# Conditioned sequence network of two attention and two state-space layers

A Trainium2 kernel in raw Bass, and a series of changes to it. Each change is traced through the code, then its result is given.

The kernel runs eight batches, in pairs with one slot `s` per batch, through attention layers 0 and 3 and state-space layers 1 and 2. Each compute engine has its own instruction stream built from Python generators: `scan` advances one of 32 units at a time, and `beside` places ticks of attention, preparation (`before`) and output (`after`) work between units. Preparation projects into the PSUM banks `pb`, forms dt and splits the B and C rows into three bfloat16 parts in `bc_parts[s]`. The scan broadcasts those rows through `b_bank` and `c_bank`, rotates small sets of slots for rows, decays and states, and sums products into `y_banks`. Counted semaphores, with thresholds built from the batch or layer-pass index and the unit index, order all engines and DMAs.

## The inputs

The reference program's inputs, by name, type and shape:

~~~text
x: float32 [8, 512, 256]
cond_2048: float32 [8, 512]
itok_S_0_1023: int32 [512]
mask_BxS_ik0: int32 [8, 512]
mask_BxSx1_fk1: float32 [8, 512, 1]
L0_cond_norm_scale: float32 [256]
L0_cond_norm_bias: float32 [256]
L0_cond_Wq: float32 [256, 256]
L0_cond_bq: float32 [256]
L0_cond_Wk: float32 [256, 256]
L0_cond_bk: float32 [256]
L0_cond_Wv: float32 [256, 256]
L0_cond_bv: float32 [256]
L0_cond_film_emb_W: float32 [512, 512]
L0_cond_film_emb_b: float32 [512]
L0_cond_film_norm_scale: float32 [256]
L0_cond_film_norm_bias: float32 [256]
L0_cond_film_out_W: float32 [256, 256]
L0_cond_film_out_b: float32 [256]
L1_cond_ln_g: float32 [256]
L1_cond_ln_b: float32 [256]
L1_cond_ada_w: float32 [768, 512]
L1_cond_ada_b: float32 [768]
L1_cond_in_proj_w: float32 [1024, 256]
L1_cond_conv_w: float32 [512, 4]
L1_cond_conv_b: float32 [512]
L1_cond_x_proj_w: float32 [96, 512]
L1_cond_dt_proj_w: float32 [512, 64]
L1_cond_dt_proj_b: float32 [512]
L1_cond_A_log: float32 [512, 16]
L1_cond_D_param: float32 [512]
L1_cond_out_proj_w: float32 [256, 512]
L2_cond_W_ada: float32 [512, 768]
L2_cond_b_ada: float32 [768]
L2_cond_gamma: float32 [256]
L2_cond_beta: float32 [256]
L2_cond_W_in: float32 [256, 1024]
L2_cond_conv_w: float32 [512, 1, 4]
L2_cond_conv_b: float32 [512]
L2_cond_W_xp: float32 [512, 96]
L2_cond_W_dt: float32 [64, 512]
L2_cond_b_dt: float32 [512]
L2_cond_A_log: float32 [512, 16]
L2_cond_D_param: float32 [512]
L2_cond_W_out: float32 [512, 256]
L3_cond_ln_w: float32 [256]
L3_cond_ln_b: float32 [256]
L3_cond_Wq: float32 [256, 256]
L3_cond_bq: float32 [256]
L3_cond_Wk: float32 [256, 256]
L3_cond_bk: float32 [256]
L3_cond_Wv: float32 [256, 256]
L3_cond_bv: float32 [256]
L3_cond_W_emb: float32 [512, 512]
L3_cond_b_emb: float32 [512]
L3_cond_ln2_w: float32 [256]
L3_cond_ln2_b: float32 [256]
L3_cond_W_out: float32 [256, 256]
L3_cond_b_out: float32 [256]
~~~

## The kernel

This version passes the check below. Parts that the changes do not touch are left out, as marked.

~~~python
from contextlib import ExitStack
import concourse.bass as bass
from concourse import mybir
P = 128
B, T, D = 8, 512, 256
TT, DC = T // P, D // P
DI, CH, N = 512, 4, 16
DTR, TAPS = 64, 4
E = 512
EC = E // P
NB = 2 * N
EPS = 1e-5
MASKED = -1e30
HEADS = (16, 8)
ATT, SSM = (0, 3), (1, 2)
HALVES = 2
HC = CH // HALVES
UNITS = HALVES * N
STATES, DECAYS, B_ROWS, C_ROWS = 4, 2, 3, 2
ALU = mybir.AluOpType
ACT = mybir.ActivationFunctionType
AX = mybir.AxisListType.X
F32, BF16, I32 = mybir.dt.float32, mybir.dt.bfloat16, mybir.dt.int32
ATT_PACK = (("wq", DC * D), ("wk", DC * D), ("wv", DC * D), ("wo", DC * D), ("bk", DC),
            ("norm_g", DC), ("norm_b", DC), ("film_g", DC), ("film_b", DC), ("emb_b", 2 * DC), ("heads", P))
SSM_PACK = (("w_in", DC * 2 * DI), ("w_x", CH * (DTR + NB)), ("w_dt", DI), ("w_out", CH * D),
            ("conv_w", CH * TAPS), ("conv_b", CH), ("dt_b", CH), ("a_log", CH * N), ("d_skip", CH),
            ("norm_g", DC), ("norm_b", DC), ("ada_b", 3 * DC))
CONST_PACK = (("ident", P), ("token", TT), ("cond", EC * B), ("keep3", B * TT), ("ones", P))
def columns(pack):
    at, out = 0, {}
    for name, n in pack:
        out[name] = (at, at + n)
        at += n
    return out, at
MOD_AT = {0: 0, 3: 2 * DC + TT, 1: 4 * DC + 2 * TT, 2: 6 * DC + 2 * TT}
MOD_PICK = 8 * DC + 2 * TT
MODS = MOD_PICK + 1
GATES_AT = 64
ATT_STAGES = dict(lead=4, norm=3, root=2, xn=2, turn=3, xnT=2, k=4, kmax=3, kexp=3, q=4, qmax=3, v=4, vkeep=3, kT=3,
                  knat=2, qT=3, qTs=2, mix=3, att=2, y=3, ynorm=3, yroot=2, yn=2, yturn=3, hidden=3, act=2, out=4, res=2)
PREP_STAGES = dict(norm=3, root=2, xn=2, turn=5, xnT=2, in01=5, in23=5, z01=5, z23=5, u01=3, u23=4, x=6, parts=5,
                   dt01=3, dt23=4, soft=6, dt=5, dtu=5)
POST_STAGES = dict(skip=3, out=6, gate=3, gather=6, res=2)
ATT_TICKS, PREP_TICKS, POST_TICKS = (sum(d.values()) for d in (ATT_STAGES, PREP_STAGES, POST_STAGES))
ATT_LINKS, PREP_LINKS, POST_LINKS = 11, 12, 1
PAIRS = B // 2
def beside(units, work, ticks):
    done = 0
    for k, _ in enumerate(units):
        while done < ticks * (k + 1) // UNITS:
            next(work, None)
            done += 1
    for _ in work:
        pass
def one_after_another(*parts):
    for part in parts:
        yield from part
def together(a, a_ticks, b, b_ticks):
    ticks, done = max(a_ticks, b_ticks), [0, 0]
    for k in range(ticks):
        for n, (chain, own) in enumerate(((a, a_ticks), (b, b_ticks))):
            while done[n] < own * (k + 1) // ticks:
                next(chain, None)
                done[n] += 1
        yield
    for _ in one_after_another(a, b):
        pass
def run_batches(eng, att, prep, post, scan):
    both = max(ATT_TICKS, PREP_TICKS)
    def mid(p, s, more):
        after, ticks = prep(2 + 4 * p + s, 2, s, 2 * p + s), PREP_TICKS
        if more:
            after, ticks = together(after, PREP_TICKS, att(2 + 4 * p + s, 0, s, 2 * p + 2 + s), ATT_TICKS), both
        return one_after_another(post(4 * p + s, 1, s, 2 * p + s), after), POST_TICKS + ticks
    def end(p, s, more):
        after, ticks = att(2 + 4 * p + (2 if more else 0) + s, 3, s, 2 * p + s), ATT_TICKS
        if more:
            after, ticks = together(after, ATT_TICKS, prep(4 + 4 * p + s, 1, s, 2 * p + 2 + s), PREP_TICKS), both
        return one_after_another(post(4 * p + 2 + s, 2, s, 2 * p + s), after), POST_TICKS + ticks
# ... lines 81 to 94 left out
def rest(ticks):
    for _ in range(ticks):
        yield
def paced(ticks, count, steps):
    passed = 0
    for n, _ in enumerate(steps):
        while passed < min(ticks - 1, ticks * (n + 1) // count):
            passed += 1
            yield
    assert n + 1 == count, (n, count)
    yield from rest(ticks - passed)
def bass_cond_seq(nc, x, out, mask_cols, mask_rows0, mask_rows3, order, const_pack, sel, att_packs, ssm_packs,
                  film_w, ada_w, att_rows, gate_rows):
    ctx = ExitStack()
    with ctx:
        def sb(name, shape, dt=F32):
            return ctx.enter_context(nc.sbuf_tensor(name, shape, dt))
        def sem(name):
            return ctx.enter_context(nc.semaphore(name))
        bank = [ctx.enter_context(nc.psum_tensor(f"bank{k}", [P, 512], F32)) for k in range(8)]
# ... lines 115 to 123 left out
        def aw(layer, name):
            return att_sb[layer][:, catt[name][0]:catt[name][1]]
        def sw(layer, name):
            return ssm_sb[layer][:, cssm[name][0]:cssm[name][1]]
        def cw(name):
            return const_sb[:, cconst[name][0]:cconst[name][1]]
# ... lines 130 to 170 left out
        q = xn
        knat = kexp[:].rearrange("p c (t d) -> p (c t) d", d=D)
        qT = xnT
        att = sb("att", [P, DC, P])
        conv_in = sb("conv_in", [P, CH * (T + TAPS - 1)])
        xpad = conv_in[:].rearrange("p (c t) -> p c t", c=CH)
        dtr, bc_rest = conv_in[0:DTR, 0:T], conv_in[DTR:DTR + NB, T:2 * T]
        bc_mid = conv_in[DTR:DTR + NB, 2 * T:2 * T + T // 2].bitcast(BF16)
        order_i = kexp[:, 0, :].bitcast(I32)
        mask_i = kexp[:, 1, 0:B * TT].bitcast(I32)
        gate_bias = state[0:B, 0, 0, :].rearrange("p (l d) -> p l d", d=D)
        silu_c = xnT[:, 0, 0:EC * B].rearrange("p (k b) -> p k b", k=EC)
        mod_raw = xnT[:, 1, 0:3 * DC * B].rearrange("p (m b) -> p m b", b=B)
        flat = kept[:].rearrange("p s c t -> p (s c t)")
        film_sb = {0: flat[:, 0:EC * 2 * D], 3: flat[:, EC * 2 * D:EC * 4 * D]}
        ada_sb = {1: flat[:, EC * 4 * D:EC * 7 * D], 2: flat[:, EC * 7 * D:EC * 10 * D]}
        film_sb, ada_sb = ({n: w.rearrange("p (k n) -> p k n", k=EC) for n, w in d.items()} for d in (film_sb, ada_sb))
        s_const, s_att_w, s_ssm_w, s_cond_w, s_rows = (sem(n) for n in (
            "const_loaded", "att_weights_loaded", "ssm_weights_loaded", "cond_weights_loaded", "rows_loaded"))
        s_silu_t, s_silu, s_cond_pe, s_gate_nat, s_links, s_neg_a, s_setup, s_zero = (sem(n) for n in (
            "cond_tanh", "cond_silu", "mod_product", "gate_rows_ready", "setup_links", "neg_a_exp", "setup_done",
            "zeroed"))
        s_x, s_mrow3, s_xfree, s_m3free, s_out_ready, *s_out = (sem(n) for n in (
            "x_loaded", "mask3_loaded", "x_next_free", "mask3_free", "x_out_ready", "x_out_stored0", "x_out_stored1"))
        a_links, a_mod, a_var, a_rstd, a_xn, a_xT, a_xnT, a_xb, a_mask, a_k, a_q, a_v, a_kshift, a_kexp, a_kn, a_kT, \
            a_knat, a_qsub, a_qexp, a_qn, a_qT, a_qTs, a_vs, a_att, a_atts, a_y, a_yT, a_hid, a_act, a_o, a_done = (
                sem("a_" + n) for n in (
                    "links", "mod_ready", "variance", "rstd", "xn_ready", "xn_turned", "xnT_ready", "x_biased",
                    "mask_row", "k_product", "q_product", "v_product", "kshift", "k_exp", "k_normed", "k_turned",
                    "k_natural", "q_shifted", "q_exp", "q_normed", "q_turned", "qT_ready", "v_ready", "att_product",
# ... lines 201 to 212 left out
        def wait_back(eng, sem_, si, k, slots, each=1):
            lag = slots if k >= slots else k + UNITS - max(j for j in range(UNITS) if j % slots == k)
            if not (isinstance(si, int) and si * UNITS + k < lag):
                eng.wait_ge(sem_, (si * UNITS + k + 1 - lag) * each)
        block = ctx.enter_context(nc.Block())
        @block.sync
        def _(sp):
            def load(b, s):
                sp.dma_start(x_next[s][:], x[b].rearrange("(t p) d -> p t d", p=P)).then_inc(s_x, 16)
                sp.dma_start(mrow_i, mask_rows0[bass.ds(b, 1), :]).then_inc(s_x, 16)
            def load_mask3(b):
                sp.dma_start(mrow3, mask_rows3[bass.ds(b, 1), :]).then_inc(s_mrow3, 16)
            def store(b, s):
                sp.wait_ge(s_out_ready, b + 1)
                sp.dma_start(out[b].rearrange("(t p) d -> p t d", p=P), x_res[s][:]).then_inc(s_out[s], 16)
            sp.dma_start(const_sb[:], const_pack).then_inc(s_const, 16)
            sp.dma_start(mask_i, mask_cols).then_inc(s_const, 16)
            sp.dma_start(order_i, order.partition_broadcast(P)).then_inc(s_out[0], 16)
            sp.dma_start(sel_sb[:], sel).then_inc(s_out[1], 16)
            sp.dma_start(film_sb[0], film_w[0].rearrange("(k p) n -> p k n", p=P)).then_inc(s_cond_w, 16)
            sp.dma_start(ada_sb[1], ada_w[1].rearrange("(k p) n -> p k n", p=P)).then_inc(s_cond_w, 16)
            load(0, 0)
            load_mask3(0)
            sp.dma_start(att_sb[0][:], att_packs[0]).then_inc(s_att_w, 16)
            sp.dma_start(ssm_sb[1][:], ssm_packs[1]).then_inc(s_ssm_w, 16)
            sp.wait_ge(a_mask, 1)
            load(1, 1)
            with sp.Fori(0, PAIRS - 1) as p:
                for s in range(2):
                    sp.wait_ge(s_xfree, 2 * p + 1 + s)
                    load(2 * p + 2 + s, s)
                for s in range(2):
                    sp.wait_ge(s_m3free, 2 * p + 1 + s)
                    load_mask3(2 * p + 1 + s)
                    store(2 * p + s, s)
            sp.wait_ge(s_m3free, B - 1)
            load_mask3(B - 1)
            store(B - 2, 0)
            store(B - 1, 1)
            for s in range(2):
                sp.wait_ge(s_out[s], 16 * (PAIRS + 1))
        @block.gpsimd
        def _(pool):
            pool.memset(neg_half[:], -0.5).then_inc(s_zero, 1)
            pool.memset(decay[:, :, :, 0:1], 0.0).then_inc(s_zero, 1)
            pool.wait_ge(s_zero, 2)
            pool.wait_ge(s_setup, 1)
            def root(norm, var, done, k):
                pool.wait_ge(var, k)
                pool.tensor_tensor(norm["rstd"][:, :, 0], norm["var_eps"][:, :, 0], neg_half[:], ALU.pow).then_inc(done, 1)
            def mod_cols(b, at, n):
                return mod_all[:, bass.ds(b, 1), at:at + n].rearrange("p b m -> p (b m)")
            def attention(ai, layer, s, b):
                src = x_next[s] if layer == 0 else x_res[s]
                if not (isinstance(ai, int) and ai == 0):
                    pool.wait_ge(a_done, ai)
                pool.tensor_copy(mod_att[:], mod_cols(b, MOD_AT[layer], 2 * DC + TT)).then_inc(a_mod, 1)
                yield from rest(ATT_STAGES["lead"] + ATT_STAGES["norm"])
                root(att_norm, a_var, a_rstd, 2 * ai + 1)
                yield from rest(ATT_STAGES["root"] + ATT_STAGES["xn"])
                pool.wait_ge(a_xn, 2 * ai * TT + TT)
                layer_at = ATT.index(layer)
                pool.tensor_tensor(src[:], src[:], out_bias[:, layer_at:layer_at + 1, :].broadcast_to([P, TT, D]),
# ... lines 276 to 282 left out
            def before(pi, layer, s, b):
                yield from rest(PREP_STAGES["norm"])
                pool.wait_ge(p_var, pi + 1)
                pool.tensor_copy(mod_prep[:], mod_cols(b, MOD_AT[layer], 2 * DC)).then_inc(p_mod, 1)
                pool.memset(xpad[:, :, 0:TAPS - 1], 0.0).then_inc(p_pad, 1)
                root(prep_norm, p_var, p_rstd, pi + 1)
                for stage in ("root", "xn", "turn", "xnT", "in01", "in23", "z01", "z23", "u01", "u23", "x", "parts",
                              "dt01", "dt23", "soft"):
                    yield from rest(PREP_STAGES[stage])
                pool.wait_ge(p_ln, pi + 1)
                for h in range(HALVES):
                    c = slice(h * HC, (h + 1) * HC)
                    pool.tensor_tensor(dt[s][:, c], dt[s][:, c], dtu[s][:, c], ALU.add).then_inc(p_dt, 1)
                    yield from rest(PREP_STAGES["dt" if h == 0 else "dtu"] // 2)
                    pool.wait_ge(p_dt, pi * HALVES + h + 1)
                    pool.wait_ge(p_u, pi * CH + CH)
                    pool.tensor_tensor(dtu[s][:, c], dt[s][:, c], u[s][:, c], ALU.mult).then_inc(p_dtu, 1)
                    yield from rest((PREP_STAGES["dt" if h == 0 else "dtu"] + 1) // 2)
            def after(qi, layer, s, b):
                pool.tensor_copy(gate_pick[:], mod_cols(b, MOD_PICK, 1)).then_inc(o_pick, 1)
                yield from rest(POST_TICKS)
            def scan(si, layer, s):
                def inject(k):
                    c = slice(k // N * HC, k // N * HC + HC)
                    pool.wait_ge(m_brow, si * UNITS + k + 1)
                    wait_back(pool, m_sum, si, k, STATES)
                    pool.tensor_tensor(state[:, k % STATES], dtu[s][:, c],
                                       b_rows[:, k % B_ROWS:k % B_ROWS + 1, :].broadcast_to([P, HC, T]),
                                       ALU.mult).then_inc(m_inject, 1)
                pool.wait_ge(p_dtu, (si + 1) * HALVES)
                inject(0)
                inject(1)
                for k in range(UNITS):
                    if k + 2 < UNITS:
                        inject(k + 2)
                    if k == N + 3:
                        pool.wait_ge(m_skip, si * HALVES + 1)
                        pool.tensor_tensor(u[s][:, 0:HC], u[s][:, 0:HC], zh[s][:, 0:HC], ALU.mult).then_inc(m_half0, 1)
                    yield
            run_batches(pool, attention, before, after, scan)
        @block.scalar
        def _(act):
            act.dma_start(film_sb[3], film_w[3].rearrange("(k p) n -> p k n", p=P)).then_inc(s_cond_w, 16)
            act.dma_start(ada_sb[2], ada_w[2].rearrange("(k p) n -> p k n", p=P)).then_inc(s_cond_w, 16)
            for n, layer in enumerate(ATT):
                for r in range(2):
                    act.dma_start(qv_bias[layer][:, r * D:(r + 1) * D], att_rows[layer][r].unsqueeze(0)).then_inc(s_rows, 16)
                act.dma_start(out_bias[:, n], att_rows[layer][2].partition_broadcast(P)).then_inc(s_rows, 16)
            for n in range(2):
                act.dma_start(gate_bias[:, n], gate_rows[n].partition_broadcast(B)).then_inc(s_rows, 16)
            act.dma_start(att_sb[3][:], att_packs[3]).then_inc(s_att_w, 16)
            act.dma_start(ssm_sb[2][:], ssm_packs[2]).then_inc(s_ssm_w, 16)
# ... lines 335 to 340 left out
            def attention(ai, layer, s, b):
                for stage in ("lead", "norm", "root", "xn", "turn"):
                    yield from rest(ATT_STAGES[stage])
                for c in range(DC):
                    act.wait_ge(a_xT, ai * DC + c + 1)
                    act.activation(xnT[:, c, :], pa[c][:], ACT.Identity, scale=aw(layer, "norm_g")[:, c:c + 1],
                                   bias=aw(layer, "norm_b")[:, c:c + 1]).then_inc(a_xnT, 1)
                for stage in ("xnT", "k", "kmax"):
                    yield from rest(ATT_STAGES[stage])
# ... lines 350 to 383 left out
            def before(pi, layer, s, b):
# ... lines 385 to 387 left out
                for c in range(DC):
                    act.wait_ge(p_xT, pi * DC + c + 1)
                    act.activation(prep_xnT[s][:, c, :], pb[c][:], ACT.Identity, scale=mod_prep[:, c:c + 1],
                                   bias=mod_prep[:, DC + c:DC + c + 1]).then_inc(p_xnT, 1)
                yield from rest(PREP_STAGES["xnT"])
                for stage, first in (("in01", 0), ("in23", 2)):
                    yield from rest(PREP_STAGES[stage])
                    for c in range(2):
                        act.wait_ge(p_in, pi * 2 * CH + first + c + 1)
                        act.activation(xpad[:, first + c, TAPS - 1:], pb[c][:], ACT.Copy).then_inc(p_xpad, 1)
                def half_z(c):
                    act.wait_ge(p_in, pi * 2 * CH + (CH + 2 if c < 2 else 2 * CH))
                    act.activation(zh[s][:, c, :], pb[c % 2][:], ACT.Copy, scale=0.5)
                    act.activation(zt[s][:, c, :], pb[c % 2][:], ACT.Tanh, scale=0.5).then_inc(p_z, 1)
                def tanh_u(c):
                    act.wait_ge(p_conv, pi * CH + c + 1)
                    act.activation(dt[s][:, c, :], u[s][:, c, :], ACT.Tanh).then_inc(p_ut, 1)
                for stage, first in (("z01", 0), ("z23", 2)):
                    yield from rest(PREP_STAGES[stage])
                    half_z(first)
                    half_z(first + 1)
                    tanh_u(first)
                    tanh_u(first + 1)
                yield from rest(PREP_STAGES["u01"] + PREP_STAGES["u23"])
                yield from rest(PREP_STAGES["x"])
                act.wait_ge(p_x, pi + 1)
                act.activation(dtr, pb[0][0:DTR, :], ACT.Copy).then_inc(p_dtr, 1)
                yield from rest(PREP_STAGES["parts"])
                act.wait_ge(p_sz, pi + 1)
                for stage, first in (("dt01", 0), ("dt23", 2)):
                    yield from rest(PREP_STAGES[stage])
                    for c in range(first, first + 2):
                        bias = sw(layer, "dt_b")[:, c:c + 1]
                        act.wait_ge(p_dtp, pi * CH + c + 1)
                        act.activation(dt[s][:, c, :], pb[(c + 1) % 2][:], ACT.Abs, bias=bias)
                        act.activation(dtu[s][:, c, :], pb[(c + 1) % 2][:], ACT.Relu, bias=bias).then_inc(p_abs, 1)
                act.wait_ge(p_abs, pi * CH + CH)
                act.activation(dt[s], dt[s], ACT.Exp, scale=-1.0).then_inc(p_exp, 1)
                act.wait_ge(p_exp, pi + 1)
                act.activation(dt[s], dt[s], ACT.Ln, bias=1.0).then_inc(p_ln, 1)
                for stage in ("soft", "dt", "dtu"):
                    yield from rest(PREP_STAGES[stage])
            def after(qi, layer, s, b):
                act.wait_ge(m_decay, (qi + 1) * UNITS * HC)
                act.wait_ge(o_pick, qi + 1)
                act.activation(gate_row[s], gate_nat[:, layer - 1, :], ACT.Copy, scale=gate_pick[on_gates, :]).then_inc(o_row, 1)
                yield from rest(POST_STAGES["skip"])
                act.wait_ge(o_gps, qi + 1)
                act.activation(gate[s], pb[0][:, 0:D], ACT.Copy).then_inc(o_gate, 1)
                yield from rest(POST_TICKS - POST_STAGES["skip"])
            def scan(si, layer, s):
                def copy_b(k):
                    act.wait_ge(m_bps, si * UNITS + k + 1)
                    wait_back(act, m_inject, si, k, B_ROWS)
                    act.activation(b_rows[:, k % B_ROWS, :], b_bank[:], ACT.Copy).then_inc(m_brow, 1)
                def copy_c(k):
                    act.wait_ge(m_cps, si * UNITS + k + 1)
                    wait_back(act, m_prod, si, k, C_ROWS)
                    act.activation(c_rows[:, k % C_ROWS, :], c_bank[:], ACT.Copy).then_inc(m_crow, 1)
                def decays(k):
                    if k % N == 0:
                        act.wait_ge(p_dt, si * HALVES + k // N + 1)
                    wait_back(act, m_scan, si, k, DECAYS)
                    for c in range(HC):
                        at = (k // N * HC + c) * N + k % N
                        act.activation(decay[:, k % DECAYS, c, 1:], dt[s][:, k // N * HC + c, 1:], ACT.Exp,
                                       scale=neg_a[layer][:, at:at + 1]).then_inc(m_decay, 1)
                copy_b(0)
                copy_b(1)
                decays(0)
                copy_c(0)
                copy_b(2)
                decays(1)
                for k in range(UNITS):
                    if k + 1 < UNITS:
                        copy_c(k + 1)
                    if k + 3 < UNITS:
                        copy_b(k + 3)
                    if k + 2 < UNITS:
                        decays(k + 2)
                    yield
            run_batches(act, attention, before, after, scan)
        @block.vector
        def _(dve):
            pro = [0]
            def setup_link(ins):
                pro[0] += 1
                ins.then_inc(s_links, 1)
                dve.wait_ge(s_links, pro[0])
            dve.wait_ge(s_const, 32)
            for s in range(2):
                dve.wait_ge(s_out[s], 16)
            dve.wait_ge(s_silu_t, 1)
            flat_c = silu_c.rearrange("p k b -> p (k b)")
            setup_link(dve.scalar_tensor_tensor(flat_c, flat_c, 1.0, cw("cond"), ALU.add, ALU.mult))
            dve.tensor_scalar(flat_c, flat_c, 0.5, None, ALU.mult).then_inc(s_silu, 1)
            keep0, keep3 = (mod_all[:, :, MOD_AT[n] + 2 * DC:MOD_AT[n] + 2 * DC + TT] for n in ATT)
            setup_link(dve.tensor_scalar(keep0, mask_i.rearrange("p (b t) -> p b t", t=TT), 1.0, None, ALU.is_equal))
# ... lines 486 to 521 left out
            for n in range(2):
                dve.wait_ge(s_cond_pe, 5 + n)
                dve.tensor_tensor(gate_nat[:, n, :], bank[4 + n][0:B, 0:D], gate_bias[:, n, :], ALU.add).then_inc(s_gate_nat, 1)
            dve.wait_ge(s_gate_nat, 2)
            dve.wait_ge(s_zero, 2)
# ... lines 527 to 529 left out
            def moments(norm, src, var, link):
                stats, mv, var_eps = norm["stats"], norm["mv"], norm["var_eps"]
                for t in range(TT):
                    ins = dve.bn_stats(stats[:, t, :], src(t))
                link(ins)
                dve.tensor_copy(var_eps[:, :, 0], stats[:, :, 2])
                for t in range(TT):
                    ins = dve.bn_aggr(mv[:, t, :], stats[:, t, :])
                link(ins)
                dve.tensor_scalar(var_eps[:, :, 0], mv[:, :, 1], EPS, None, ALU.add).then_inc(var, 1)
            def normed(norm, src, dst, root, k, done):
                dve.wait_ge(root, k)
                for t in range(TT):
                    dve.tensor_scalar(dst[:, t, :], src(t), norm["mv"][:, t, 0:1], norm["rstd"][:, t, 0:1], ALU.subtract,
                                      ALU.mult).then_inc(done, 1)
            def chain(sem_, base, length):
                count = [0]
                def link(ins):
                    count[0] += 1
                    ins.then_inc(sem_, 1)
                    dve.wait_ge(sem_, base * length + count[0])
                return link, count
            def halves(tile, h):
                return tile[:, 2 * h:2 * h + 2, :]
            def by_token(b):
                return b[:].rearrange("p (t d) -> p t d", d=D)
            def attention(ai, layer, s, b):
# ... lines 557 to 617 left out
                for c in range(DC):
                    dve.wait_ge(a_hid, ai * DC + c + 1)
                    dve.scalar_tensor_tensor(xnT[:, c, :], qT[:, c, :], 1.0, kexp[:, c, :], ALU.add,
                                             ALU.mult).then_inc(a_act, 1)
                yield from rest(ATT_STAGES["act"] + ATT_STAGES["out"])
                dve.wait_ge(a_xb, ai + 1)
# ... lines 624 to 632 left out
            def before(pi, layer, s, b):
# ... lines 634 to 657 left out
                for first, stage in ((0, "u01"), (2, "u23")):
                    for c in range(first, first + 2):
                        dve.wait_ge(p_ut, pi * CH + c + 1)
                        dve.scalar_tensor_tensor(u[s][:, c, :], dt[s][:, c, :], 1.0, u[s][:, c, :], ALU.add,
                                                 ALU.mult).then_inc(p_u, 1)
                    yield from rest(PREP_STAGES[stage])
                dve.wait_ge(p_z, pi * CH + CH)
                dve.scalar_tensor_tensor(zh[s], zt[s], 1.0, zh[s], ALU.add, ALU.mult).then_inc(p_sz, 1)
                yield from rest(PREP_STAGES["x"])
                parts = bc_parts[s]
                dve.wait_ge(p_x, pi + 1)
                rows, part = pb[0][DTR:DTR + NB, :], lambda k: parts[k * NB:(k + 1) * NB, :]
                link(dve.tensor_copy(part(2), rows))
                link(dve.tensor_tensor(bc_rest, rows, part(2), ALU.subtract))
                link(dve.tensor_copy(bc_mid, bc_rest))
                dve.tensor_copy(part(1), bc_mid)
                link(dve.tensor_tensor(part(0), bc_rest, bc_mid, ALU.subtract))
                dve.sem_inc(p_parts, 1)
                for stage in ("parts", "dt01", "dt23"):
                    yield from rest(PREP_STAGES[stage])
                dve.wait_ge(p_dtp, pi * CH + CH)
                for stage in ("soft", "dt", "dtu"):
                    yield from rest(PREP_STAGES[stage])
                assert count[0] == PREP_LINKS, count
            def skip(s, layer, h, si):
                dve.wait_ge(m_sum, si * UNITS + (h + 1) * N)
                for c in range(HC):
                    at = h * HC + c
                    ins = dve.scalar_tensor_tensor(u[s][:, at, :], u[s][:, at, :], sw(layer, "d_skip")[:, at:at + 1],
                                                   y_banks[c][:], ALU.mult, ALU.add)
                ins.then_inc(m_skip, 1)
            def after(qi, layer, s, b):
                link, count = chain(o_links, qi, POST_LINKS)
                skip(s, layer, 1, qi)
                dve.wait_ge(m_skip, qi * HALVES + 2)
                dve.tensor_tensor(u[s][:, HC:], u[s][:, HC:], zh[s][:, HC:], ALU.mult).then_inc(o_gated, 1)
                yield from rest(POST_STAGES["skip"] + POST_STAGES["out"])
                dve.wait_ge(o_gate, qi + 1)
                for h in range(2):
                    dve.wait_ge(o_o, qi * 2 + h + 1)
                    dve.tensor_tensor(halves(gated_out[s], h), by_token(pa[h]), gate[s].unsqueeze(1).broadcast_to([P, 2, D]),
                                      ALU.mult).then_inc(o_og, 1)
                if layer == 1:
                    dve.wait_ge(o_og, qi * 2 + 2)
                    dve.wait_ge(s_out[s], 8 * (b - s) + 16)
                    link(dve.tensor_tensor(x_res[s][:], x_next[s][:], gated_out[s], ALU.add))
                    dve.sem_inc(s_xfree, 1)
                yield from rest(POST_STAGES["gate"] + POST_STAGES["gather"])
                if layer == 2:
                    for h in range(2):
                        dve.wait_ge(o_g, (qi // 4 * 2 + qi % 4 - 2) * 2 + h + 1 if isinstance(qi, int) else (b * 2 + h + 1))
                        ins = dve.tensor_tensor(halves(x_res[s], h), by_token(pb[h]), halves(x_res[s], h), ALU.add)
                    link(ins)
                yield from rest(POST_STAGES["res"])
                assert count[0] == POST_LINKS, count
            def scan(si, layer, s):
                def step(k):
                    dve.wait_ge(m_decay, (si * UNITS + k + 1) * HC)
                    dve.wait_ge(m_inject, si * UNITS + k + 1)
                    st = state[:, k % STATES].rearrange("p c t -> p (c t)")
                    dve.tensor_tensor_scan(st, decay[:, k % DECAYS].rearrange("p c t -> p (c t)"), st, 0.0, ALU.mult,
                                           ALU.add).then_inc(m_scan, 1)
                step(0)
                for k in range(UNITS):
                    if k + 1 < UNITS:
                        step(k + 1)
                    dve.wait_ge(m_scan, si * UNITS + k + 1)
                    dve.wait_ge(m_crow, si * UNITS + k + 1)
                    st = state[:, k % STATES]
                    dve.tensor_tensor(st, st, c_rows[:, k % C_ROWS:k % C_ROWS + 1, :].broadcast_to([P, HC, T]),
                                      ALU.mult).then_inc(m_prod, 1)
                    if k == N + 1:
                        skip(s, layer, 0, si)
                    yield
            run_batches(dve, attention, before, after, scan)
        @block.tensor
        def _(pe):
# ... lines 735 to 751 left out
            def turn(src, banks, done):
                for c in range(DC):
                    for t in range(TT):
                        ins = pe.transpose(banks[c][:, t * P:(t + 1) * P], src[:, t, c * P:(c + 1) * P], ident)
                        if t == TT - 1:
                            ins.then_inc(done, 1)
                        yield
            def per_token(banks, weights, lhs, chunks, done, ones=None, bias=None):
                for t in range(TT):
                    dst = banks[t // 2][:, (t % 2) * D:(t % 2 + 1) * D]
                    if bias is not None:
                        pe.matmul(dst, ones, bias, start=True, stop=False)
                    for c in range(chunks):
                        ins = pe.matmul(dst, lhs(c, t), weights(c), start=(c == 0 and bias is None), stop=(c == chunks - 1))
                        if t % 2 and c == chunks - 1:
                            ins.then_inc(done, 1)
                        yield
# ... lines 769 to 771 left out
                def keys():
                    for e in range(DC):
                        for c in range(DC):
                            pe.matmul(pa[e][:], w["wk"][:, c, e * P:(e + 1) * P], xnT[:, c, :], start=(c == 0), stop=False)
                            yield
                        pe.matmul(pa[e][:], ones_row[0], mask_row, start=False, stop=True).then_inc(a_k, 1)
                        yield
                def keys_back():
                    for t in range(TT):
                        for c in range(DC):
                            ins = pe.transpose(pa[t // 2][:, (t % 2) * D + c * P:(t % 2) * D + (c + 1) * P],
                                               kexp[:, c, t * P:(t + 1) * P], ident)
                            if t % 2 and c == DC - 1:
                                ins.then_inc(a_kT, 1)
                            yield
                def mix():
                    over, free = (v, knat) if layer == 0 else (knat, v)
                    for c in range(DC):
                        for t in range(TT):
                            ins = pe.matmul(pa[c][:, 0:P], over[:, t, c * P:(c + 1) * P], free[:, t, c * P:(c + 1) * P],
                                            start=(t == 0), stop=(t == TT - 1))
                            if t == TT - 1:
                                ins.then_inc(a_att, 1)
                            yield
                def mixed():
                    for t in range(TT):
                        for c in range(DC):
                            ins = pe.matmul(pa[t // 2][:, (t % 2) * D + c * P:(t % 2) * D + (c + 1) * P],
                                            qT[:, c, t * P:(t + 1) * P], att[:, c, :], start=True, stop=True)
                            if c == DC - 1:
                                ins.then_inc(a_y, 1)
                            yield
# ... lines 804 to 842 left out
            def before(pi, layer, s, b):
# ... lines 844 to 847 left out
                def turn_and_gather():
                    for c in range(DC):
                        for t in range(TT):
                            ins = pe.matmul(pb[c][:], xn[:, t, c * P:(c + 1) * P], permute[:, t, :],
                                            start=(t == 0), stop=(t == TT - 1))
                            if t == TT - 1:
                                ins.then_inc(p_xT, 1)
                            yield
                def expand(first, taken, count):
                    for e in range(first, first + 2):
                        if taken is not None:
                            pe.wait_ge(taken, count + e - first)
                        for c in range(DC):
                            ins = pe.matmul(pb[e % 2][:], w_in[:, c, e * P:(e + 1) * P], xnT[:, c, :],
                                            start=(c == 0), stop=(c == DC - 1))
                            if c == DC - 1:
                                ins.then_inc(p_in, 1)
                            yield
                def steps_b_c():
                    for c in range(CH):
                        ins = pe.matmul(pb[0][0:DTR + NB, :], w_x[:, c, :], u[s][:, c, :], start=(c == 0), stop=(c == CH - 1))
                        if c == CH - 1:
                            ins.then_inc(p_x, 1)
                        yield
                def steps(first):
                    for c in range(first, first + 2):
                        if c == 0:
                            pe.wait_ge(p_dtr, pi + 1)
                        elif c == 1:
                            pe.wait_ge(p_parts, pi + 1)
                        else:
                            pe.wait_ge(p_abs, pi * CH + c - 1)
                        pe.matmul(pb[(c + 1) % 2][:], w_dt[:, c * P:(c + 1) * P], dtr, start=True, stop=True).then_inc(p_dtp, 1)
                        yield
                for stage in ("norm", "root", "xn"):
                    yield from rest(PREP_STAGES[stage])
                pe.wait_ge(p_xn, pi * TT + TT)
                yield from paced(PREP_STAGES["turn"], DC * TT, turn(xn, pb, p_xT) if layer == 1 else turn_and_gather())
                yield from rest(PREP_STAGES["xnT"])
# ... lines 887 to 892 left out
                yield from rest(1)
                yield from paced(PREP_STAGES["z23"] - 1, 2 * DC, expand(6, p_z, pi * CH + 1))
                for stage in ("u01", "u23"):
                    yield from rest(PREP_STAGES[stage])
                pe.wait_ge(p_u, pi * CH + CH)
                pe.wait_ge(p_z, pi * CH + CH)
                yield from paced(PREP_STAGES["x"], CH, steps_b_c())
                yield from rest(PREP_STAGES["parts"])
                yield from paced(PREP_STAGES["dt01"], 2, steps(0))
                yield from rest(1)
                yield from paced(PREP_STAGES["dt23"] - 1, 2, steps(2))
                for stage in ("soft", "dt", "dtu"):
                    yield from rest(PREP_STAGES[stage])
            def after(qi, layer, s, b):
                w_out = sw(layer, "w_out").rearrange("p (c n) -> p c n", c=CH)
                yield from rest(POST_STAGES["skip"])
                pe.wait_ge(o_gated, qi + 1)
                pe.wait_ge(m_half0, qi + 1)
                pe.wait_ge(o_row, qi + 1)
                pe.matmul(pb[0][:, 0:D], ones_row8, gate_row[s], start=True, stop=True).then_inc(o_gps, 1)
                yield from paced(POST_STAGES["out"], CH * TT, per_token(
                    pa, lambda c: w_out[:, c, :], lambda c, t: u[s][:, c, t * P:(t + 1) * P], CH, o_o))
                yield from rest(POST_STAGES["gate"])
                if layer == 2:
                    pe.wait_ge(o_gate, qi + 1)
                    pe.wait_ge(o_og, qi * 2 + 2)
                    yield from paced(POST_STAGES["gather"], TT * TT, per_token(
                        pb, lambda c: gated_out[s][:, c, :], lambda c, t: permute[:, c, t * P:(t + 1) * P], TT, o_g))
                else:
                    yield from rest(POST_STAGES["gather"])
                yield from rest(POST_STAGES["res"])
            def scan(si, layer, s):
                parts = bc_parts[s]
                def spread(row, dst, done):
                    pe.matmul(dst[:], sel_sb[:, row:row + 1].broadcast_to([3 * NB, P]), parts[:], start=True,
                              stop=True).then_inc(done, 1)
                def spread_b(k):
                    wait_back(pe, m_brow, si, k, 1)
                    spread(k % N, b_bank, m_bps)
                def spread_c(k):
                    wait_back(pe, m_crow, si, k, 1)
                    spread(N + k % N, c_bank, m_cps)
                def sum_up(k):
                    pe.wait_ge(m_prod, si * UNITS + k + 1)
                    if k % N == 0 and not (isinstance(si, int) and si == 0 and k == 0):
                        pe.wait_ge(m_skip, si * HALVES + k // N)
                    for c in range(HC):
                        ins = pe.matmul(y_banks[c][:], ident, state[:, k % STATES, c, :], start=(k % N == 0),
                                        stop=(k % N == N - 1))
                    ins.then_inc(m_sum, 1)
                pe.wait_ge(p_parts, si + 1)
                spread_b(0)
                spread_b(1)
                spread_c(0)
                spread_b(2)
                for k in range(UNITS):
                    if k + 1 < UNITS:
                        spread_c(k + 1)
                    if k + 3 < UNITS:
                        spread_b(k + 3)
                    if k >= 1:
                        sum_up(k - 1)
                    yield
                sum_up(UNITS - 1)
            run_batches(pe, attention, before, after, scan)
def kernel(**inputs):
# ... lines 959 to 962 left out
    a = {k: np.asarray(v) for k, v in inputs.items()}
    def chunks(w):
        c = w.shape[0] // P
        return w.reshape(c, P, -1).transpose(1, 0, 2).reshape(P, -1)
    def cols(vec):
        return vec.reshape(-1, P).T
    def rows_of(w):
        full = np.zeros((P, w.shape[1]), w.dtype)
        full[:w.shape[0]] = w
        return full
    def pack(parts, names):
        return np.ascontiguousarray(np.concatenate([parts[n] for n, _ in names], axis=1))
    arrays, args = {}, {}
    nc = bacc.Bacc("TRN2", target_bir_lowering=False, num_devices=1)
    def give(name, array):
        array = np.ascontiguousarray(array)
        arrays[name] = array
        return nc.dram_tensor(name, array.shape, mb.dt.from_np(array.dtype), kind="ExternalInput").ap()
    def heads(n):
        w = np.arange(P) // (D // n)
        return (w[:, None] == w[None, :]).astype(np.float32)
# ... lines 984 to 997 left out
    for layer in SSM:
        g = lambda s: a[f"L{layer}_cond_{s}"]
        if layer == 1:
            w_in, w_x, w_dt, w_out, ada = (g(s).T for s in ("in_proj_w", "x_proj_w", "dt_proj_w", "out_proj_w", "ada_w"))
            conv, dt_b, ng, nb, ab = g("conv_w"), g("dt_proj_b"), g("ln_g"), g("ln_b"), g("ada_b")
        else:
            w_in, w_x, w_dt, w_out, ada = (g(s) for s in ("W_in", "W_xp", "W_dt", "W_out", "W_ada"))
            conv, dt_b, ng, nb, ab = g("conv_w")[:, 0, :], g("b_dt"), g("gamma"), g("beta"), g("b_ada")
        parts = dict(w_in=chunks(w_in), w_x=chunks(w_x), w_dt=rows_of(w_dt), w_out=chunks(w_out), conv_w=chunks(conv),
                     conv_b=cols(g("conv_b")), dt_b=cols(dt_b), a_log=chunks(g("A_log")), d_skip=cols(g("D_param")),
                     norm_g=cols(ng), norm_b=cols(nb), ada_b=cols(ab))
        ssm_packs[layer] = give(f"ssm_pack_{layer}", pack(parts, SSM_PACK))
        ada_w[layer] = give(f"ada_w_{layer}", ada)
        gate_rows.append(give(f"gate_row_{layer}", ab[2 * D:]))
    mask = a["mask_BxSx1_fk1"].reshape(B, T)
# ... lines 1013 to 1017 left out
    sel = np.tile(np.eye(NB), (3, 1)).astype(mb.dt.np(BF16))
# ... lines 1019 to 1024 left out
    out = nc.dram_tensor("out", (B, T, D), mb.dt.float32, kind="ExternalOutput").ap()
# ... lines 1026 to 1030 left out
~~~

## The check

Each version is built for the chip and then run in the instruction-level simulator with its race detector on. The run must end, and the outputs must be finite and agree with the reference within bounds. A version can fail by a data race (a PSUM bank conflict among them), a semaphore race, a deadlock, NaN or inf, wrong values, a read of memory that it has not written, or a refusal by the build. The simulator fills memory that was never written with NaN and refuses most reads of bytes that still belong to an earlier tile.

## Change 1, to the kernel above

This one passes the check and is taken as given; some later changes start from it.

~~~diff
--- before.py
+++ after.py
@@ -23,7 +23,7 @@
 F32, BF16, I32 = mybir.dt.float32, mybir.dt.bfloat16, mybir.dt.int32
 ATT_PACK = (("wq", DC * D), ("wk", DC * D), ("wv", DC * D), ("wo", DC * D), ("bk", DC),
             ("norm_g", DC), ("norm_b", DC), ("film_g", DC), ("film_b", DC), ("emb_b", 2 * DC), ("heads", P))
-SSM_PACK = (("w_in", DC * 2 * DI), ("w_x", CH * (DTR + NB)), ("w_dt", DI), ("w_out", CH * D),
+SSM_PACK = (("w_in", DC * 2 * DI), ("w_x", CH * (DTR + 3 * NB)), ("w_dt", DI), ("w_out", CH * D),
             ("conv_w", CH * TAPS), ("conv_b", CH), ("dt_b", CH), ("a_log", CH * N), ("d_skip", CH),
             ("norm_g", DC), ("norm_b", DC), ("ada_b", 3 * DC))
 CONST_PACK = (("ident", P), ("token", TT), ("cond", EC * B), ("keep3", B * TT), ("ones", P))
@@ -43,7 +43,7 @@
                    dt01=3, dt23=4, soft=6, dt=5, dtu=5)
 POST_STAGES = dict(skip=3, out=6, gate=3, gather=6, res=2)
 ATT_TICKS, PREP_TICKS, POST_TICKS = (sum(d.values()) for d in (ATT_STAGES, PREP_STAGES, POST_STAGES))
-ATT_LINKS, PREP_LINKS, POST_LINKS = 11, 12, 1
+ATT_LINKS, PREP_LINKS, POST_LINKS = 11, 13, 1
 PAIRS = B // 2
 def beside(units, work, ticks):
     done = 0
@@ -174,8 +174,7 @@
         att = sb("att", [P, DC, P])
         conv_in = sb("conv_in", [P, CH * (T + TAPS - 1)])
         xpad = conv_in[:].rearrange("p (c t) -> p c t", c=CH)
-        dtr, bc_rest = conv_in[0:DTR, 0:T], conv_in[DTR:DTR + NB, T:2 * T]
-        bc_mid = conv_in[DTR:DTR + NB, 2 * T:2 * T + T // 2].bitcast(BF16)
+        dtr, bc_rest = conv_in[0:DTR, 0:T], conv_in[0:3 * NB, T:2 * T]
         order_i = kexp[:, 0, :].bitcast(I32)
         mask_i = kexp[:, 1, 0:B * TT].bitcast(I32)
         gate_bias = state[0:B, 0, 0, :].rearrange("p (l d) -> p l d", d=D)
@@ -419,8 +418,8 @@
                     for c in range(first, first + 2):
                         bias = sw(layer, "dt_b")[:, c:c + 1]
                         act.wait_ge(p_dtp, pi * CH + c + 1)
-                        act.activation(dt[s][:, c, :], pb[(c + 1) % 2][:], ACT.Abs, bias=bias)
-                        act.activation(dtu[s][:, c, :], pb[(c + 1) % 2][:], ACT.Relu, bias=bias).then_inc(p_abs, 1)
+                        act.activation(dt[s][:, c, :], pb[c % 2][:], ACT.Abs, bias=bias)
+                        act.activation(dtu[s][:, c, :], pb[c % 2][:], ACT.Relu, bias=bias).then_inc(p_abs, 1)
                 act.wait_ge(p_abs, pi * CH + CH)
                 act.activation(dt[s], dt[s], ACT.Exp, scale=-1.0).then_inc(p_exp, 1)
                 act.wait_ge(p_exp, pi + 1)
@@ -665,13 +664,14 @@
                 dve.scalar_tensor_tensor(zh[s], zt[s], 1.0, zh[s], ALU.add, ALU.mult).then_inc(p_sz, 1)
                 yield from rest(PREP_STAGES["x"])
                 parts = bc_parts[s]
-                dve.wait_ge(p_x, pi + 1)
-                rows, part = pb[0][DTR:DTR + NB, :], lambda k: parts[k * NB:(k + 1) * NB, :]
-                link(dve.tensor_copy(part(2), rows))
-                link(dve.tensor_tensor(bc_rest, rows, part(2), ALU.subtract))
-                link(dve.tensor_copy(bc_mid, bc_rest))
-                dve.tensor_copy(part(1), bc_mid)
-                link(dve.tensor_tensor(part(0), bc_rest, bc_mid, ALU.subtract))
+                dve.wait_ge(p_x, pi * 2 + 2)
+                rows = pb[1][0:3 * NB, :]
+                link(dve.tensor_copy(parts[:], rows))
+                link(dve.tensor_tensor(bc_rest, rows, parts[:], ALU.subtract))
+                dve.tensor_copy(parts[NB:2 * NB, :], bc_rest[NB:2 * NB, :])
+                link(dve.tensor_copy(parts[2 * NB:, :], bc_rest[2 * NB:, :]))
+                link(dve.tensor_tensor(bc_rest[2 * NB:, :], bc_rest[2 * NB:, :], parts[2 * NB:, :], ALU.subtract))
+                link(dve.tensor_copy(parts[2 * NB:, :], bc_rest[2 * NB:, :]))
                 dve.sem_inc(p_parts, 1)
                 for stage in ("parts", "dt01", "dt23"):
                     yield from rest(PREP_STAGES[stage])
@@ -864,11 +864,12 @@
                                 ins.then_inc(p_in, 1)
                             yield
                 def steps_b_c():
-                    for c in range(CH):
-                        ins = pe.matmul(pb[0][0:DTR + NB, :], w_x[:, c, :], u[s][:, c, :], start=(c == 0), stop=(c == CH - 1))
-                        if c == CH - 1:
-                            ins.then_inc(p_x, 1)
-                        yield
+                    for rows_out, cols in ((pb[0][0:DTR, :], slice(0, DTR)), (pb[1][0:3 * NB, :], slice(DTR, None))):
+                        for c in range(CH):
+                            ins = pe.matmul(rows_out, w_x[:, c, cols], u[s][:, c, :], start=(c == 0), stop=(c == CH - 1))
+                            if c == CH - 1:
+                                ins.then_inc(p_x, 1)
+                            yield
                 def steps(first):
                     for c in range(first, first + 2):
                         if c == 0:
@@ -877,7 +878,7 @@
                             pe.wait_ge(p_parts, pi + 1)
                         else:
                             pe.wait_ge(p_abs, pi * CH + c - 1)
-                        pe.matmul(pb[(c + 1) % 2][:], w_dt[:, c * P:(c + 1) * P], dtr, start=True, stop=True).then_inc(p_dtp, 1)
+                        pe.matmul(pb[c % 2][:], w_dt[:, c * P:(c + 1) * P], dtr, start=True, stop=True).then_inc(p_dtp, 1)
                         yield
                 for stage in ("norm", "root", "xn"):
                     yield from rest(PREP_STAGES[stage])
@@ -896,7 +897,7 @@
                     yield from rest(PREP_STAGES[stage])
                 pe.wait_ge(p_u, pi * CH + CH)
                 pe.wait_ge(p_z, pi * CH + CH)
-                yield from paced(PREP_STAGES["x"], CH, steps_b_c())
+                yield from paced(PREP_STAGES["x"], 2 * CH, steps_b_c())
                 yield from rest(PREP_STAGES["parts"])
                 yield from paced(PREP_STAGES["dt01"], 2, steps(0))
                 yield from rest(1)
@@ -1003,7 +1004,7 @@
         else:
             w_in, w_x, w_dt, w_out, ada = (g(s) for s in ("W_in", "W_xp", "W_dt", "W_out", "W_ada"))
             conv, dt_b, ng, nb, ab = g("conv_w")[:, 0, :], g("b_dt"), g("gamma"), g("beta"), g("b_ada")
-        parts = dict(w_in=chunks(w_in), w_x=chunks(w_x), w_dt=rows_of(w_dt), w_out=chunks(w_out), conv_w=chunks(conv),
+        parts = dict(w_in=chunks(w_in), w_x=chunks(np.concatenate([w_x] + 2 * [w_x[:, DTR:]], axis=1)), w_dt=rows_of(w_dt), w_out=chunks(w_out), conv_w=chunks(conv),
                      conv_b=cols(g("conv_b")), dt_b=cols(dt_b), a_log=chunks(g("A_log")), d_skip=cols(g("D_param")),
                      norm_g=cols(ng), norm_b=cols(nb), ada_b=cols(ab))
         ssm_packs[layer] = give(f"ssm_pack_{layer}", pack(parts, SSM_PACK))
~~~

## Change 2, to the kernel above

~~~diff
--- before.py
+++ after.py
@@ -419,8 +419,8 @@
                     for c in range(first, first + 2):
                         bias = sw(layer, "dt_b")[:, c:c + 1]
                         act.wait_ge(p_dtp, pi * CH + c + 1)
-                        act.activation(dt[s][:, c, :], pb[(c + 1) % 2][:], ACT.Abs, bias=bias)
-                        act.activation(dtu[s][:, c, :], pb[(c + 1) % 2][:], ACT.Relu, bias=bias).then_inc(p_abs, 1)
+                        act.activation(dt[s][:, c, :], pb[c % 2][:], ACT.Abs, bias=bias)
+                        act.activation(dtu[s][:, c, :], pb[c % 2][:], ACT.Relu, bias=bias).then_inc(p_abs, 1)
                 act.wait_ge(p_abs, pi * CH + CH)
                 act.activation(dt[s], dt[s], ACT.Exp, scale=-1.0).then_inc(p_exp, 1)
                 act.wait_ge(p_exp, pi + 1)
~~~

The change makes the scalar engine's `Abs` and `Relu` activations read `pb[c % 2]` instead of `pb[(c + 1) % 2]`. Two things are to be checked: whether the bank read for chunk `c` is the one that `steps` writes for that chunk, and whether the waits on `p_dtp` and `p_abs` keep each read apart from the tensor engine's writes to the same bank.

`steps` writes chunk `c` to `pb[(c + 1) % 2]`, so chunk 0 goes to `pb[1]` and chunk 1 to `pb[0]`. The activations now read `pb[0]` for chunk 0 and `pb[1]` for chunk 1, the opposite bank each time. `Abs` for chunk 0 therefore reads `pb[0]`, the bank that `steps_b_c` wrote.

Before that read the scalar engine waits for `p_sz` and for `p_dtp` at `pi * CH + 1`. The matmul behind that count waits only for `p_dtr`, the scalar engine's own copy. `p_sz` is raised by the vector instruction on `zh[s]`, which stands in front of the two instructions that read `rows`, partitions 64 to 95 of `pb[0]`. The `tensor_copy` into `part(2)` and the subtract into `bc_rest` are thus unordered against `Abs`, which reads all 128 partitions of that bank.

The Trainium skill, page "PSUM — Partial Sum Buffer", counts two reads by different engines in one bank and quadrant as a collision. The wrong chunk values are a second fault, but they show only when outputs are compared; the collision comes first, at chunk 0.

Verdict: it fails with a data race.

Result: the version failed with a data race.

~~~text
PsumBankConflict: PSUM bank conflict (core 0): Activation READ(bank6) and the earlier DVE READ(bank6) both use PSUM bank 6, partitions 64-95, and nothing orders them: the earlier instruction is DVE instruction #168 and engine Activation is only synchronized with DVE instructions through #166. Two engines may not access one 2048-byte PSUM bank within the same 32-partition quadrant at the same time, reads included and whether or not their bytes overlap (here partitions 64-95 on DVE and 0-127 on Activation): the bank is one single-ported RAM per partition and the hardware does not arbitrate. On trn2 the NEFF runs to completion and NRT reports TRAINIUM_NC_ERROR_TYPE_PSUM_COLLISION (NRT_EXEC_COMPLETED_WITH_ERR, code 1004), a colliding read can return corrupted data and a colliding Activation or DVE write is mostly dropped; measured for every pairing of a PE write, an Activation read or write and a DVE read or write in one block, clean across quadrants and across banks. Order the two with a semaphore wait, or put them on different banks. (neuron-cc's scheduler fences such pairs, in a pass concourse does not run; Tile serializes the accesses to each PSUM bank.)
[cut]
~~~

## Change 3, on top of change 1

~~~diff
--- before.py
+++ after.py
@@ -189,8 +189,8 @@
         s_silu_t, s_silu, s_cond_pe, s_gate_nat, s_links, s_neg_a, s_setup, s_zero = (sem(n) for n in (
             "cond_tanh", "cond_silu", "mod_product", "gate_rows_ready", "setup_links", "neg_a_exp", "setup_done",
             "zeroed"))
-        s_x, s_mrow3, s_xfree, s_m3free, s_out_ready, *s_out = (sem(n) for n in (
-            "x_loaded", "mask3_loaded", "x_next_free", "mask3_free", "x_out_ready", "x_out_stored0", "x_out_stored1"))
+        s_x, s_mrow3, s_xfree, s_m3free, s_out_ready, s_out = (sem(n) for n in (
+            "x_loaded", "mask3_loaded", "x_next_free", "mask3_free", "x_out_ready", "x_out_stored"))
         a_links, a_mod, a_var, a_rstd, a_xn, a_xT, a_xnT, a_xb, a_mask, a_k, a_q, a_v, a_kshift, a_kexp, a_kn, a_kT, \
             a_knat, a_qsub, a_qexp, a_qn, a_qT, a_qTs, a_vs, a_att, a_atts, a_y, a_yT, a_hid, a_act, a_o, a_done = (
                 sem("a_" + n) for n in (
@@ -223,11 +223,11 @@
                 sp.dma_start(mrow3, mask_rows3[bass.ds(b, 1), :]).then_inc(s_mrow3, 16)
             def store(b, s):
                 sp.wait_ge(s_out_ready, b + 1)
-                sp.dma_start(out[b].rearrange("(t p) d -> p t d", p=P), x_res[s][:]).then_inc(s_out[s], 16)
+                sp.dma_start(out[b].rearrange("(t p) d -> p t d", p=P), x_res[s][:]).then_inc(s_out, 16)
             sp.dma_start(const_sb[:], const_pack).then_inc(s_const, 16)
             sp.dma_start(mask_i, mask_cols).then_inc(s_const, 16)
-            sp.dma_start(order_i, order.partition_broadcast(P)).then_inc(s_out[0], 16)
-            sp.dma_start(sel_sb[:], sel).then_inc(s_out[1], 16)
+            sp.dma_start(order_i, order.partition_broadcast(P)).then_inc(s_out, 16)
+            sp.dma_start(sel_sb[:], sel).then_inc(s_out, 16)
             sp.dma_start(film_sb[0], film_w[0].rearrange("(k p) n -> p k n", p=P)).then_inc(s_cond_w, 16)
             sp.dma_start(ada_sb[1], ada_w[1].rearrange("(k p) n -> p k n", p=P)).then_inc(s_cond_w, 16)
             load(0, 0)
@@ -248,8 +248,7 @@
             load_mask3(B - 1)
             store(B - 2, 0)
             store(B - 1, 1)
-            for s in range(2):
-                sp.wait_ge(s_out[s], 16 * (PAIRS + 1))
+            sp.wait_ge(s_out, 16 * (B + 2))
         @block.gpsimd
         def _(pool):
             pool.memset(neg_half[:], -0.5).then_inc(s_zero, 1)
@@ -409,7 +408,7 @@
                     tanh_u(first + 1)
                 yield from rest(PREP_STAGES["u01"] + PREP_STAGES["u23"])
                 yield from rest(PREP_STAGES["x"])
-                act.wait_ge(p_x, pi + 1)
+                act.wait_ge(p_x, pi * 2 + 1)
                 act.activation(dtr, pb[0][0:DTR, :], ACT.Copy).then_inc(p_dtr, 1)
                 yield from rest(PREP_STAGES["parts"])
                 act.wait_ge(p_sz, pi + 1)
@@ -427,7 +426,6 @@
                 for stage in ("soft", "dt", "dtu"):
                     yield from rest(PREP_STAGES[stage])
             def after(qi, layer, s, b):
-                act.wait_ge(m_decay, (qi + 1) * UNITS * HC)
                 act.wait_ge(o_pick, qi + 1)
                 act.activation(gate_row[s], gate_nat[:, layer - 1, :], ACT.Copy, scale=gate_pick[on_gates, :]).then_inc(o_row, 1)
                 yield from rest(POST_STAGES["skip"])
@@ -474,8 +472,7 @@
                 ins.then_inc(s_links, 1)
                 dve.wait_ge(s_links, pro[0])
             dve.wait_ge(s_const, 32)
-            for s in range(2):
-                dve.wait_ge(s_out[s], 16)
+            dve.wait_ge(s_out, 32)
             dve.wait_ge(s_silu_t, 1)
             flat_c = silu_c.rearrange("p k b -> p (k b)")
             setup_link(dve.scalar_tensor_tensor(flat_c, flat_c, 1.0, cw("cond"), ALU.add, ALU.mult))
@@ -699,7 +696,7 @@
                                       ALU.mult).then_inc(o_og, 1)
                 if layer == 1:
                     dve.wait_ge(o_og, qi * 2 + 2)
-                    dve.wait_ge(s_out[s], 8 * (b - s) + 16)
+                    dve.wait_ge(s_out, 16 * (b + 1))
                     link(dve.tensor_tensor(x_res[s][:], x_next[s][:], gated_out[s], ALU.add))
                     dve.sem_inc(s_xfree, 1)
                 yield from rest(POST_STAGES["gate"] + POST_STAGES["gather"])
~~~

The change merges the two `s_out` semaphores into one, raises the `dtr` copy's `p_x` threshold, and removes the `m_decay` wait from `after`. Two things are to be checked: whether `s_out` at `16 * (b + 1)` proves that the store last reading `x_res[s]` has fully landed, and whether the bytes of `gate_row[s]` are no longer in use when the activation writes them.

The `order` and `sel` loads raise `s_out` to 32, and each store adds 16. For `b` = 2 the vector engine waits for `16 * (b + 1)` = 48 before it overwrites `x_res[0]`, whose last reader is the store of batch 0. The count fits only if store 0 lands before store 1. The sync queue waits for `s_out_ready` before each store and for `s_out` only at the end, so stores 0 and 1 can be in flight together.

Sixteen DMA engines finish a transfer independently, and the Trainium skill, page "DMA: Bandwidth & Descriptors", says that two transfers in flight on one semaphore can fill a count meant for the first. Store 1's increments can help bring 48, so the wait may pass while store 0 still reads `x_res[0]`.

Before the write of `gate_row[s]`, the removed wait had counted 64 decays per scan, which read `dt[s]`. Now only `o_pick` stands there. Pool's copy of `gate_pick` follows `inject(31)`, which waits for the `m_sum` of unit 27, so it proves at least the decays up to unit 27. The fault is the ambiguous count, met at the third of eight batches.

Verdict: it fails with a semaphore race.

Result: the version failed with a semaphore race.

~~~text
SemaphoreRace: DVE (I-5687) waits for semaphore $118 x_out_stored >= 48, which can be met by SP (I-112) (incremented it to 48) and also by SP (I-120) (incremented it to 64): on hardware the wait may pass after either.
~~~

## Change 4, on top of change 1

~~~diff
--- before.py
+++ after.py
@@ -409,7 +409,7 @@
                     tanh_u(first + 1)
                 yield from rest(PREP_STAGES["u01"] + PREP_STAGES["u23"])
                 yield from rest(PREP_STAGES["x"])
-                act.wait_ge(p_x, pi + 1)
+                act.wait_ge(p_x, pi * 2 + 1)
                 act.activation(dtr, pb[0][0:DTR, :], ACT.Copy).then_inc(p_dtr, 1)
                 yield from rest(PREP_STAGES["parts"])
                 act.wait_ge(p_sz, pi + 1)
~~~

The change raises the threshold of the scalar engine's `p_x` wait before the `dtr` copy from `pi + 1` to `pi * 2 + 1`. Two things are to be checked: whether that count is reached exactly when this batch's `pb[0][0:DTR, :]` product is complete, and whether the copy, through `p_dtr`, still precedes the `steps` matmul that overwrites `pb[0]`.

In `steps_b_c` of the version it starts from, the first four matmuls write `pb[0][0:DTR, :]` and the next four write `pb[1][0:3 * NB, :]`. Each group raises `p_x` at `c == CH - 1`, so the count is `2 * pi` when preparation `pi` begins, `2 * pi + 1` after its first product and `2 * pi + 2` after its second. The Trainium skill, page "TensorE: Matmul & The Clock Gate", states that matmuls complete in program order, so `pi * 2 + 1` means that all four accumulations into `pb[0]` are done; for `pi` = 1 that is 3. The product itself waits for `p_u` and `p_z`, whose increments come from work that the scalar queue feeds before this copy, so the new threshold closes no circle.

The copy raises `p_dtr` once per preparation. In `steps`, `c == 0` waits for `p_dtr` at `pi + 1` and then writes `pb[0]` and reads `dtr`, so the copy has finished reading the bank and filling the operand. While the copy runs, the second product and the vector engine's `rows` use `pb[1]`, another bank.

Verdict: it passes the check.

Result: the version passed the check.
